# A change to a kernel

A Trainium2 kernel in raw Bass. Each change is traced through the code before it is run; then its result is given, and at the end why.

## The inputs

From the reference program:

~~~python
kernel_name = 'mk_conv_preact_d4_conv_nchw1024_r4_f8f649'
~~~

The reference program's inputs, by name, type and shape:

~~~text
x: float32 [32, 256, 14, 14]
L0_conv_w1: float32 [8, 64, 256, 1, 1]
L0_conv_w2: float32 [8, 64, 64, 3, 3]
L0_conv_w3: float32 [8, 256, 64, 1, 1]
L0_conv_r1_w: float32 [256, 8]
L0_conv_r1_b: float32 [8]
L0_conv_r2_w: float32 [64, 8]
L0_conv_r2_b: float32 [8]
L0_conv_r3_w: float32 [64, 8]
L0_conv_r3_b: float32 [8]
L0_conv_bn1_g: float32 [64]
L0_conv_bn1_b: float32 [64]
L0_conv_bn1_m: float32 [64]
L0_conv_bn1_v: float32 [64]
L0_conv_bn2_g: float32 [64]
L0_conv_bn2_b: float32 [64]
L0_conv_bn2_m: float32 [64]
L0_conv_bn2_v: float32 [64]
L0_conv_bn3_g: float32 [256]
L0_conv_bn3_b: float32 [256]
L0_conv_bn3_m: float32 [256]
L0_conv_bn3_v: float32 [256]
L1_conv_in_proj_w: float32 [768, 256]
L1_conv_in_proj_b: float32 [768]
L1_conv_dw_w: float32 [256, 1, 3]
L1_conv_dw_b: float32 [256]
L1_conv_dbc_w: float32 [34, 256]
L1_conv_dbc_b: float32 [34]
L1_conv_A_log: float32 [2, 8]
L1_conv_Dparam: float32 [2]
L1_conv_mobius: float32 [2, 4]
L1_conv_out_proj_w: float32 [256, 256]
L1_conv_out_proj_b: float32 [256]
L2_conv_conv1_w: float32 [64, 256]
L2_conv_conv1_b: float32 [64]
L2_conv_bn1_g: float32 [64]
L2_conv_bn1_b: float32 [64]
L2_conv_bn1_m: float32 [64]
L2_conv_bn1_v: float32 [64]
L2_conv_off_w: float32 [18, 64, 3, 3]
L2_conv_off_b: float32 [18]
L2_conv_dconv_w: float32 [64, 64, 3, 3]
L2_conv_dconv_b: float32 [64]
L2_conv_bn2_g: float32 [64]
L2_conv_bn2_b: float32 [64]
L2_conv_bn2_m: float32 [64]
L2_conv_bn2_v: float32 [64]
L2_conv_conv2_w: float32 [256, 64]
L2_conv_conv2_b: float32 [256]
L2_conv_bn3_g: float32 [256]
L2_conv_bn3_b: float32 [256]
L2_conv_bn3_m: float32 [256]
L2_conv_bn3_v: float32 [256]
L3_conv_w1: float32 [64, 256, 1, 1]
L3_conv_w2: float32 [64, 64, 3, 3]
L3_conv_w3: float32 [256, 64, 1, 1]
L3_conv_g1: float32 [64]
L3_conv_b1: float32 [64]
L3_conv_m1: float32 [64]
L3_conv_v1: float32 [64]
L3_conv_g2: float32 [64]
L3_conv_b2: float32 [64]
L3_conv_m2: float32 [64]
L3_conv_v2: float32 [64]
L3_conv_g3: float32 [256]
L3_conv_b3: float32 [256]
L3_conv_m3: float32 [256]
L3_conv_v3: float32 [256]
~~~

## The kernel

This version passes the check below. Parts that the changes do not touch are left out, as marked.

~~~python
from contextlib import ExitStack
import concourse.bass as bass
from concourse import mybir
ALU = mybir.AluOpType
ACT = mybir.ActivationFunctionType
AX = mybir.AxisListType
F32 = mybir.dt.float32
BATCH, CH, HW = 32, 256, 14
N = HW * HW
G = 2
GROUPS = BATCH // G
CC = CH // 128
W = G * N
MID = 64
EXPERTS = 8
TAPS = 9
HEADS, STATE = 2, 8
HD = CH // HEADS
DBC = 1 + 2 * STATE
HT = N // 2
HR = HW // 2
# ... lines 22 to 26 left out
PAD = HW + 2
XD = HD + DBC
# ... lines 29 to 31 left out
STAGES = 4
(BN_A1, BN_A2, BN_A3, BN_C1, BN_C2, BN_C3, BN_D1, BN_D2, BN_D3) = (0, 1, 2, 4, 5, 6, 8, 9, 10)
NBN = 12
ROW_A, ROW_D, ROW_MOB = 0, HEADS * STATE, HEADS * STATE + HEADS
ROW_BC = ROW_MOB + 4 * HEADS
ROW_R = [ROW_BC + EXPERTS * i for i in range(3)]
ROW_DBC = ROW_BC + 3 * EXPERTS
ROW_OFF = ROW_DBC + HEADS * DBC
ROWS = ROW_OFF + 2 * TAPS
def shape_constants():
# ... lines 42 to 47 left out
    tt = np.arange(CHUNK)
# ... lines 49 to 82 left out
    for parts in (parts98, parts128, parts_scan):
        where, at, cols = {}, 0, []
# ... lines 85 to 93 left out
    def __init__(self, sem, per=1):
        self.sem, self.per = sem, per
    def count(self, g, k=None):
        return g * self.per + (self.per if k is None else k)
class Chain:
    def __init__(self, sem, per):
        self.sem, self.per, self.at = sem, per, 0
# ... lines 101 to 103 left out
    def count(self, g, back=0):
        return g * self.per + self.at - back
    def end(self, what):
        assert self.at == self.per, (what, self.at, self.per)
        self.at = 0
class Banks:
    def __init__(self, tiles, filled, drained, fills):
        assert fills % len(tiles) == 0
        self.tiles, self.nb, self.per = tiles, len(tiles), fills // len(tiles)
        self.sems = filled, drained
    def tile(self, f):
        return self.tiles[f % self.nb]
    def filled(self, f):
        return self.sems[0][f % self.nb]
    def drained(self, f):
        return self.sems[1][f % self.nb]
    def empty(self, g, f):
# ... lines 121 to 127 stand in the diff
def step_order(stages):
    return sorted(((i + 1) / STEPS[s], -s, i) for s in stages for i in range(STEPS[s]))
# ... lines 130 to 142 left out
def build(nc, a, out, at98, at128, at_scan):
    ctx = ExitStack()
    with ctx:
        def sb(name, shape):
            return ctx.enter_context(nc.sbuf_tensor(name, shape, F32))
# ... lines 148 to 150 left out
        c128 = sb("c128", [128, a["c128"].shape[1]])
        bnp = sb("bnp", [128, 5, NBN])
# ... lines 153 to 159 stand in the diff
        w1 = sb("w1", [128, EXPERTS, CC * MID])
        w2 = sb("w2", [128, EXPERTS, 6 * MID])
# ... lines 162 to 165 left out
        cvec = sb("cvec", [128, 16])
        dbcw = sb("dbcw", [128, CC, HEADS, DBC])
# ... lines 168 to 174 stand in the diff
        d3w = sb("d3w", [MID, CH])
        def k98(name, *dims):
            lo, hi = (at98 if name in at98 else at_scan)[name]
            v = (c98 if name in at98 else c_scan)[:, lo:hi]
            if len(dims) == 2:
                v = v.rearrange("p (x y) -> p x y", x=dims[0])
# ... lines 181 to 187 left out
        Y = [sb(f"y{s}", [128, CC, G, N]) for s in range(STAGES)]
# ... lines 189 to 195 left out
        ve = [sb(f"ve{s}", [128, 4]) for s in range(STAGES)]
        rs = [sb(f"rs{s}", [128, 4]) for s in range(STAGES)]
# ... lines 198 to 202 left out
        a_w1 = sb("a_w1", [128, G, CC, MID])
        a_w2 = sb("a_w2", [128, G, 6, MID])
        a_w3 = sb("a_w3", [128, G, 128])
        a_pad = sb("a_pad", [128, G, PAD, PAD])
        a_sum = sb("a_sum", [128, 2, G])
        a_mean = sb("a_mean", [128, 2, G])
        a_h2 = sb("a_h2", [128, G, N])
# ... lines 210 to 214 left out
        b_xf = sb("b_xf", [128, CC, G, N])
# ... lines 216 to 253 left out
        b_De = sb("b_De", [HT, HEADS, CHUNK])
        PM = sb("b_pm", [HT, 2, HEADS, N])
# ... lines 256 to 262 stand in the diff
        c_te = c_df[:, :, :].rearrange("p (t b k d) v -> p t b k d v", t=2, b=G, k=TAPS)
        c_wt = sb("c_wt", [HS, 2, G, TAPS, HW, HW])
        c_wm = [sb(f"c_wm{j}", [HT, 2, N]) for j in range(2)]
# ... lines 266 to 274 stand in the diff
        s_w = c_wt[0:HT, 0, 0].rearrange("p k y x -> p (k y x)")[:, 0:1568].rearrange("p (v n) -> p v n", n=N)
        c_scan = c_wt[0:HT, 0, 1].rearrange("p k y x -> p (k y x)")[:, 0:a["c_scan"].shape[1]]
        S = c_wt[0:HT, 1, 0].rearrange("p k y x -> p (k y x)")[:, 0:HEADS * N].rearrange("p (h n) -> p h n", h=HEADS)
        s_half = sb("s_half", [128, Q8])
        s_m = sb("s_m", [128, HEADS, 4])
        bn_r = sb("bn_r", [128, NBN])
# ... lines 281 to 285 left out
        A = banks("a", [0], 9)
        B = banks("b", [2, 3, 4], 30)
        C = banks("c", [5], 7)
        CT = banks("ct", [6, 7], 26)
        D = banks("d", [1], 6)
        def sig(name, per=1):
# ... lines 292 to 300 left out
        rstd = [sig(f"rstd{s}") for s in range(STAGES)]
        normed = [sig(f"normed{s}", 4) for s in range(STAGES)]
        pads_zero = sem("pads_zero")
# ... lines 304 to 307 left out
        setup_s = sem("setup_s")
# ... lines 309 to 335 left out
        c_wt_v = sig("c_wt_by_vector", 2)
        c_wt_p = sig("c_wt_by_pool", 2)
        d_h1 = sig("d_h1_written")
        d_h2_ok = sig("d_h2_written")
# ... lines 340 to 342 left out
            return v[g] if isinstance(g, int) else v[bass.ds(g, 1)].rearrange("o p b n -> (o p) b n")
        def bilinear(tt, t, b):
# ... lines 345 to 350 stand in the diff
        loads = [(c98[:, :], a["c98"]), (c128[:, :], a["c128"]), (c_scan, a["c_scan"]), (bnp[:, :, :], a["bnp"]), (rows[:, :], a["rows"]),
                 (w1[:, :, :], a["w1"]), (r1[:, :, :], a["r1"]), (r23[:, :, :], a["r23"]),
                 (w2[:, :, :], a["w2"]), (w3[:, :, :], a["w3"]), (inw[:, :, :, :], a["inw"]), (cvec[:, :], a["cvec"]),
                 (dbcw[:, :, :, :], a["dbcw"]), (outw[:, :, :, :], a["outw"]), (c1w[:, :, :], a["c1w"]),
                 (offw[:, :, :], a["offw"]), (dcw[:, :], a["dcw"]), (c2w[:, :], a["c2w"]), (d1w[:, :, :], a["d1w"]),
                 (d2w[:, :, :], a["d2w"]), (d3w[:, :], a["d3w"])]
        ALL_IN = 16 * len(loads)
        @block.sync
        def _(sp):
            for dst, src in loads:
                sp.dma_start(dst, src).then_inc(consts_in, 16)
# ... lines 362 to 380 left out
        def _(pe):
            def mm(o, l, r, start=True, stop=True):
                return nc.tensor.matmul(o, l, r, start=start, stop=stop)
            def group_mean(s, g, bank, f, rhs, ready):
                pe.wait_ge(ready.sem, ready.count(g))
                pe.wait_ge(bank.drained(f), bank.empty(g, f))
                t = bank.tile(f)
                mm(t[:, 0:4], k128("group"), rhs).then_inc(bank.filled(f), 1)
            def route(g, bank, f, mean, ws, b0):
                pe.wait_ge(bank.drained(f), bank.empty(g, f))
                t = bank.tile(f)
                for b in range(G):
                    o = t[:, b * EXPERTS:(b + 1) * EXPERTS]
                    for j, w in enumerate(ws):
                        m = mean[j][:, b:b + 1]
# ... lines 396 to 405 stand in the diff
                    group_mean(0, g, A, 0, mv[0][:, :, 0], stats[0])
                if i == 2:
                    group_mean(0, g, A, 1, dq[0][:, :], spread[0])
                if i == 3:
                    pe.wait_ge(a_md_ok.sem, a_md_ok.count(g))
                    route(g, A, 2, [a_md[:, 2 * c:2 * c + 2] for c in range(CC)],
                          [r1[:, c, :] for c in range(CC)], ROW_R[0])
                if i == 5:
# ... lines 414 to 425 stand in the diff
                if i == 8:
# ... lines 427 to 437 stand in the diff
                if i == 10:
                    pe.wait_ge(a_mix.sem, a_mix.count(g, 3))
                    pe.wait_ge(A.drained(5), A.full(g, 5))
                    for m in range(CC):
                        pe.wait_ge(A.drained(7 + m), A.empty(g, 7 + m))
                        t = A.tile(7 + m)
# ... lines 444 to 446 left out
                        last.then_inc(A.filled(7 + m), 1)
            def stage1(i, g):
# ... lines 449 to 452 left out
                if i == 4:
                    pe.wait_ge(normed[1].sem, normed[1].count(g))
                    for m in range(6):
                        pe.wait_ge(B.drained(2 + m), B.empty(g, 2 + m))
# ... lines 457 to 460 left out
                if i == 6:
                    pe.wait_ge(b_xf_ok.sem, b_xf_ok.count(g))
                    for k, (tt, b) in enumerate([(tt, b) for tt in range(2) for b in range(G)]):
                        pe.wait_ge(B.drained(8 + k), B.empty(g, 8 + k))
                        t = B.tile(8 + k)
# ... lines 466 to 476 stand in the diff
                    pe.wait_ge(B.drained(10), B.full(g, 10))
                    pe.wait_ge(B.drained(11), B.full(g, 11))
                    for k, (tt, b) in enumerate([(tt, b) for tt in range(2) for b in range(G)]):
                        pe.wait_ge(B.drained(12 + k), B.empty(g, 12 + k))
# ... lines 481 to 486 left out
                if i == 9:
                    pe.wait_ge(b_rd.sem, b_rd.count(g))
                    pe.wait_ge(B.drained(16), B.empty(g, 16))
# ... lines 490 to 493 left out
                    for b in range(G):
                        pe.wait_ge(B.drained(17 + b), B.empty(g, 17 + b))
# ... lines 496 to 503 left out
                    for k in range(2):
                        pe.wait_ge(B.drained(19 + k), B.empty(g, 19 + k))
# ... lines 506 to 509 left out
                if i == 10:
                    pe.wait_ge(b_cr_ok.sem, b_cr_ok.count(g))
                    for b in range(G):
                        pe.wait_ge(B.drained(21 + b), B.empty(g, 21 + b))
# ... lines 514 to 532 left out
                if i == 12:
# ... lines 534 to 537 left out
                    for tt in range(2):
                        pe.wait_ge(B.drained(24 + tt), B.empty(g, 24 + tt))
# ... lines 540 to 548 left out
                if i == 13:
                    pe.wait_ge(B.drained(24), B.full(g, 24))
                    pe.wait_ge(B.drained(25), B.full(g, 25))
                    for h in range(HEADS):
                        pe.wait_ge(B.drained(26 + h), B.empty(g, 26 + h))
# ... lines 554 to 559 left out
                if i == 15:
                    pe.wait_ge(b_y2_ok.sem, b_y2_ok.count(g))
                    for m in range(CC):
                        pe.wait_ge(B.drained(28 + m), B.empty(g, 28 + m))
# ... lines 564 to 567 left out
            def stage2(i, g):
                if i == 1:
                    group_mean(2, g, C, 0, mv[2][:, :, 0], stats[2])
                if i == 2:
                    group_mean(2, g, C, 1, dq[2][:, :], spread[2])
# ... lines 573 to 582 stand in the diff
                    t = C.tile(3)
                    for tt in range(2):
                        for b in range(G):
                            o = t[0:HS, (2 * tt + b) * 2 * TAPS:(2 * tt + b + 1) * 2 * TAPS]
                            for j in range(6):
                                at = (b * PAD + 2 * (j // 3) + HR * tt) * PAD + j % 3
                                mm(o, c_flat[:, at:at + HS], offw[:, j, :], start=(j == 0), stop=False)
                            last = mm(o, ones[0:1, 0:HS], rows[0:1, ROW_OFF:ROW_OFF + 2 * TAPS], start=False)
                    last.then_inc(C.filled(3), 1)
                if i == 5:
                    for k in range(8):
                        tt, b, h = k // 4, k // 2 % 2, k % 2
# ... lines 595 to 607 stand in the diff
                            for n in range(2):
                                src = c_wt[:, n, b, tap, HR * m:HR * (m + 1), :].rearrange("p y x -> p (y x)")
# ... lines 610 to 638 stand in the diff
                        pe.wait_ge(C.drained(5 + m), C.empty(g, 5 + m))
                        t = C.tile(5 + m)
                        mm(t[:, 0:W], c2w[:, m * 128:(m + 1) * 128], c_v[:, :]).then_inc(C.filled(5 + m), 1)
            def stage3(i, g):
                if i == 1:
                    group_mean(3, g, D, 0, mv[3][:, :, 0], stats[3])
                if i == 2:
                    group_mean(3, g, D, 1, dq[3][:, :], spread[3])
# ... lines 647 to 663 stand in the diff
                        pe.wait_ge(D.drained(4 + m), D.empty(g, 4 + m))
                        t = D.tile(4 + m)
                        mm(t[:, 0:W], d3w[:, m * 128:(m + 1) * 128], d_h2[:, :]).then_inc(D.filled(4 + m), 1)
            pe.wait_ge(consts_in, ALL_IN)
            pe.wait_ge(pads_zero, 1)
            mm(ps[0][:, 0:ROW_BC], ones[0:1, :], rows[0:1, 0:ROW_BC]).then_inc(setup_pe, 1)
            pe.wait_ge(setup, 1)
# ... lines 671 to 679 left out
        def _(act):
            def fn(o, i, f, **kw):
                return nc.scalar.activation(o, i, f, **kw)
            def halves(g, bank, f, pad, j, sums=None):
                act.wait_ge(bank.filled(f), bank.full(g, f))
                t = bank.tile(f)
# ... lines 686 to 695 stand in the diff
                    act.wait_ge(A.filled(f), A.full(g, f))
                    t = A.tile(f)
                    fn(a_e[:, :], t[:, 0:G * EXPERTS], ACT.Tanh, scale=0.5).then_inc(A.drained(f), 1)
                if i == 3:
                    half_tanh(2)
                if i == 5:
                    halves(g, A, 3, a_pad, BN_A1, a_sum[:, 0, :])
                if i == 6:
                    half_tanh(4)
                if i == 8:
# ... lines 706 to 716 stand in the diff
                if i == 10:
                    for m in range(CC):
                        act.wait_ge(A.drained(7 + m), A.full(g, 7 + m))
                        fn(a_u[:, m, :], a_t[:, m, :], ACT.Relu, bias=bn_b[:, BN_A3 + m:BN_A3 + m + 1])\
                            .then_inc(a_u_ok.sem, 1)
            def stage1(i, g):
                if i == 4:
                    for m in range(6):
# ... lines 725 to 730 left out
                        fn(o, t[:, 0:W].rearrange("p (b n) -> p b n", b=G), ACT.Silu,
                                     bias=cvec[:, m:m + 1]).then_inc(B.drained(2 + m), 1)
                if i == 5:
                    act.wait_ge(B.drained(6), B.full(g, 6))
                    act.wait_ge(B.drained(7), B.full(g, 7))
                    fn(b_gate[:, :, :], b_gate[:, :, :], ACT.Silu).then_inc(b_gate_ok.sem, 1)
                    act.wait_ge(b_dw.sem, b_dw.count(g))
                    fn(b_xf[:, :, :, :], b_xf[:, :, :, :], ACT.Silu).then_inc(b_xf_ok.sem, 1)
                if i in (6, 7):
                    f, dst = ((8, XT), (12, XP))[i - 6]
                    for k in (0, 2):
                        act.wait_ge(B.filled(f + k), B.full(g, f + k))
                        t = B.tile(f + k)
                        fn(dst[:, k // 2, k % 2, :, :],
                                     t[0:HT, 0:HEADS * XD].rearrange("p (h x) -> p h x", h=HEADS), ACT.Copy).then_inc(B.drained(f + k), 1)
                if i == 8:
# ... lines 747 to 750 left out
                    fn(b_ab[:, :].unsqueeze(2), x, ACT.Abs, scale=LOG2E).then_inc(b_abs.sem, 1)
                    act.wait_ge(b_u_ok.sem, b_u_ok.count(g))
                    fn(b_ln[:, :], b_u[:, :], ACT.Ln).then_inc(b_l.sem, 1)
                if i == 9:
                    for b in range(G):
                        act.wait_ge(B.filled(17 + b), B.full(g, 17 + b))
                        t = B.tile(17 + b)
                        fn(RE[:, 2 * b:2 * b + 2, :].rearrange("p h n -> p (h n)"), t[0:CS, 0:W], ACT.Exp,
                                     scale=-1.0).then_inc(B.drained(17 + b), 1)
                    act.wait_ge(B.drained(16), B.full(g, 16))
                    fn(EE[:, :, :, :], AD[:, :, :, :], ACT.Exp, scale=-1.0).then_inc(b_ee.sem, 1)
                if i == 11:
                    act.wait_ge(B.filled(23), B.full(g, 23))
                    t = B.tile(23)
                    fn(US[:, :, :].rearrange("p j d -> p (j d)"), t[0:CS, 0:4 * HD], ACT.Copy).then_inc(B.drained(23), 1)
                if i == 12:
                    act.wait_ge(B.filled(24), B.full(g, 24))
                    t = B.tile(24)
                    fn(YT[:, 0, :, :, 0:HD].rearrange("p b h d -> p (b h) d"),
                                 t[0:HT, 0:4 * HD].rearrange("p (j d) -> p j d", d=HD), ACT.Copy).then_inc(B.drained(24), 1)
                if i == 15:
                    for m in range(CC):
                        act.wait_ge(B.filled(28 + m), B.full(g, 28 + m))
                        t = B.tile(28 + m)
                        fn(b_o[:, m, :], t[:, 0:W], ACT.Silu, bias=cvec[:, 14 + m:15 + m]).then_inc(B.drained(28 + m), 1)
            def scale_shift(s, g):
                act.wait_ge(norm_shift[s].sem, norm_shift[s].count(g))
                for c in range(CC):
                    for b in range(G):
                        j = 2 * c + b
                        fn(Y[s][:, c, b, :], X[s][:, c, b, :], ACT.Identity, scale=rs[s][:, j:j + 1],
                           bias=gs[s][:, j:j + 1]).then_inc(normed[s].sem, 1)
            def stage2(i, g):
                if i == 3:
# ... lines 785 to 792 stand in the diff
                    fn(c_ab[:, :, :], c_df[:, :, :], ACT.Abs).then_inc(c_ab_ok.sem, 1)
                    act.wait_ge(c_ab_ok.sem, c_ab_ok.count(g))
                    fn(c_df[:, :, :], c_ab[:, :, :], ACT.Relu,
                       bias=1.0, scale=-1.0).then_inc(c_te_ok.sem, 1)
                if i == 5:
                    for k in range(0, 8, 2):
                        act.wait_ge(CT.filled(k), CT.full(g, k))
                        t = CT.tile(k)
# ... lines 801 to 816 stand in the diff
                        j = BN_C3 + m
                        fn(c_o[:, m, :], t[:, 0:W], ACT.Relu, scale=bn_s[:, j:j + 1],
                                     bias=bn_b[:, j:j + 1]).then_inc(C.drained(5 + m), 1)
            def stage3(i, g):
                if i == 3:
# ... lines 822 to 832 stand in the diff
                        act.wait_ge(D.filled(4 + m), D.full(g, 4 + m))
                        t = D.tile(4 + m)
                        fn(d_sq3[:, m, :], t[:, 0:W], ACT.Square, bias=1.0).then_inc(D.drained(4 + m), 1)
            act.wait_ge(setup_r, 1)
            fn(b_A[:, :], rowb[:, ROW_A:ROW_A + HEADS * STATE], ACT.Exp).then_inc(setup_a, 1)
            act.wait_ge(setup, 2)
            act.wait_ge(pads_zero, NZERO)
            for_rounds(act, [stage0, stage1, stage2, stage3])
        @block.gpsimd
        def _(pool):
            def tt(o, x, y, op):
                return nc.gpsimd.tensor_tensor(out=o, in0=x, in1=y, op=op)
# ... lines 845 to 851 stand in the diff
                    ins.then_inc(x_done[s].sem, 1)
            def stage0(i, g):
                rstd_of(0, i, g, A)
# ... lines 855 to 860 left out
            def stage1(i, g):
                rstd_of(1, i, g, B)
                if i == 8:
                    pool.wait_ge(b_abs.sem, b_abs.count(g))
                    tt(b_ex[:, :], s_half[0:HT, :], b_ab[:, :], ALU.pow).then_inc(b_e.sem, 1)
# ... lines 866 to 893 left out
            def stage2(i, g):
                rstd_of(2, i, g, C)
                if i == 6:
                    pool.wait_ge(c_te_ok.sem, c_te_ok.count(g))
                    for t in range(2):
                        bilinear(tt, t, 1).then_inc(c_wt_p.sem, 1)
                if i == 11:
                    pool.wait_ge(x_done[4].sem, x_done[4].count(g, 0))
                    for m in range(CC):
                        pool.wait_ge(C.drained(5 + m), C.full(g, 5 + m))
                        add_input(3, g, m, c_o[:, m, :], X[2][:, m, :, :])
# ... lines 905 to 918 stand in the diff
            for_rounds(pool, [stage0, stage1, stage2, stage3])
        @block.vector
        def _(v):
            def tt(o, x, y, op):
                return nc.vector.tensor_tensor(out=o, in0=x, in1=y, op=op)
            def ts(o, x, s1, s2, op0, op1=None):
                if op1 is None:
                    return nc.vector.tensor_scalar(o, x, s1, None, op0)
                return nc.vector.tensor_scalar(o, x, s1, s2, op0, op1)
# ... lines 928 to 930 left out
            def norm(s, i, g, bank, ready):
                ch = chains[s]
                if i == 0:
# ... lines 934 to 938 left out
                    tt(mv[s][:, :, 1], st[s][:, :, 2], st[s][:, :, 5], ALU.add).then_inc(ch.sem, ch.step())
                    tt(mv[s][:, :, 0], st[s][:, :, 1], st[s][:, :, 4], ALU.add).then_inc(stats[s].sem, 1)
                if i == 1:
# ... lines 942 to 950 left out
                    tt(ve[s][:, :], dd[s][:, :, 0], dd[s][:, :, 1], ALU.add).then_inc(ch.sem, ch.step())
# ... lines 952 to 954 left out
                if i == 2:
                    v.wait_ge(bank.filled(1), bank.full(g, 1))
                    t = bank.tile(1)
                    ts(ve[s][:, :], t[:, 0:4], GN_EPS, None, ALU.add).then_inc(bank.drained(1), 1)
                if i == 3 and s >= 2:
                    v.wait_ge(rstd[s].sem, rstd[s].count(g))
                    stt(gs[s][:, :], gm[s][:, :], -1.0, rs[s][:, :], ALU.mult, ALU.mult)\
                        .then_inc(norm_shift[s].sem, 1)
                elif i == 3:
                    v.wait_ge(rstd[s].sem, rstd[s].count(g))
# ... lines 965 to 1013 left out
            def stage1(i, g):
# ... lines 1015 to 1085 left out
                if i == 10:
# ... lines 1087 to 1106 left out
                    tt(MC3[:, :, :].rearrange("p (r h) t -> p r (h t)", h=HEADS),
                              MC2[:, :, :].rearrange("p (r h) t -> p r (h t)", h=HEADS),
                              b_De[:, :, :].rearrange("p h t -> p (h t)").unsqueeze(1)
                              .to_broadcast([HT, 4, HEADS * CHUNK]), ALU.add).then_inc(ch.sem, ch.step())
# ... lines 1111 to 1122 left out
                if i == 12:
                    v.wait_ge(B.filled(25), B.full(g, 25))
                    t = B.tile(25)
                    nc.vector.tensor_copy(YT[:, 1, :, :, 0:HD].rearrange("p b h d -> p (b h) d"),
                                                   t[0:HT, 0:4 * HD].rearrange("p (j d) -> p j d", d=HD)).then_inc(B.drained(25), 1)
                if i == 13:
                    v.wait_ge(b_gate_ok.sem, b_gate_ok.count(g))
                    for h in range(HEADS):
                        v.wait_ge(B.filled(26 + h), B.full(g, 26 + h))
                        t = B.tile(26 + h)
                        tt(b_y1[:, h, :], b_gate[:, h, :], t[:, 0:W], ALU.mult).then_inc(B.drained(26 + h), 1)
            def stage2(i, g):
                norm(2, i, g, C, x_done[2])
                if i == 4:
                    v.wait_ge(C.filled(3), C.full(g, 3))
                    t = C.tile(3)
                    J = 2 * TAPS
                    tt(c_py[:, :, :].rearrange("p (m b) j -> p m b j", b=G),
                                 t[0:HS, 0:4 * J].rearrange("p (m b j) -> p m b j", m=2, b=G),
                                 k128("grid")[0:HS].rearrange("p (m j) -> p m j", m=2).unsqueeze(2)
                                 .to_broadcast([HS, 2, G, J]), ALU.add).then_inc(C.drained(3), 1)
                    v.wait_ge(C.drained(3), C.full(g, 3))
                    tt(c_df[:, :, :], c_py[:, :, :].rearrange("p q j -> p (q j)").unsqueeze(2)
                       .to_broadcast([HS, 4 * J, HW]),
                       k128("iota14")[0:HS].unsqueeze(1).to_broadcast([HS, 4 * J, HW]), ALU.subtract).then_inc(c_df_ok.sem, 1)
                if i == 5:
                    for k in range(1, 8, 2):
                        v.wait_ge(CT.filled(k), CT.full(g, k))
                        t = CT.tile(k)
                        w = TAPS * MID // 2
                        nc.vector.tensor_copy(c_z[:, k // 4, k // 2 % 2, w:2 * w], t[0:HT, 0:w]).then_inc(CT.drained(k), 1)
                if i == 6:
                    v.wait_ge(c_te_ok.sem, c_te_ok.count(g))
# ... lines 1156 to 1181 stand in the diff
                        j = BN_D3 + m
                        stt(d_t[:, m, :], d_sq3[:, m, :], bn_s[:, j:j + 1],
                                   Y[3][:, m].rearrange("p b n -> p (b n)"), ALU.mult, ALU.add).then_inc(ch.sem, ch.step())
                        v.wait_ge(ch.sem, ch.count(g))
                        ins = stt(OUT[:, m].rearrange("p b n -> p (b n)"), d_t[:, m, :], bn_b[:, j:j + 1],
# ... lines 1187 to 1194 left out
            ts(bn_t[:, :], bnp[:, 3, :], BN_EPS, None, ALU.add).then_inc(setup_p, 1)
# ... lines 1196 to 1199 left out
            v.wait_ge(setup_s, 1)
# ... lines 1201 to 1209 left out
            ts(s_a[:, 6:8], s_a[:, 2:4], 0.001, None, ALU.max).then_inc(setup_p, 1)
            v.wait_ge(setup_s, 2)
# ... lines 1212 to 1258 left out
def kernel(**inputs):
# ... lines 1260 to 1263 left out
    def halves(x):
        return np.concatenate([x, x], 0)
# ... lines 1266 to 1273 left out
    def bn_columns(names):
        cols = np.zeros((128, NBN), np.float32)
# ... lines 1276 to 1290 left out
    arrays = {
# ... lines 1292 to 1302 left out
        "inw": chan(f["L1_conv_in_proj_w"].T).reshape(128, CC, 6, 128),
        "cvec": np.concatenate([f["L1_conv_in_proj_b"].reshape(6, 128).T, chan(f["L1_conv_dw_w"]).reshape(128, 6),
                                f["L1_conv_dw_b"].reshape(CC, 128).T, f["L1_conv_out_proj_b"].reshape(CC, 128).T], 1),
        "dbcw": chan(f["L1_conv_dbc_w"].T).reshape(128, CC, HEADS, DBC),
# ... lines 1307 to 1313 stand in the diff
        "d3w": f["L3_conv_w3"].reshape(CH, MID).T,
    }
    nc = bacc.Bacc("TRN2", target_bir_lowering=False, num_devices=1)
    args = {}
    for name, x in arrays.items():
        arrays[name] = x = np.ascontiguousarray(x)
        args[name] = nc.dram_tensor(f"in_{name}", x.shape, F32, kind="ExternalInput").ap()
    out = nc.dram_tensor("out_0", (BATCH, CH, N), F32, kind="ExternalOutput").ap()
# ... lines 1322 to 1324 left out
~~~

## The check

Each version is built for the chip and then run in the instruction-level simulator with its race detector on. The run must end, and the outputs must be finite and agree with the reference within bounds. A version can fail by a data race, a semaphore race, a deadlock, NaN or inf, wrong values, a read of memory that it has not written, or a refusal by the build. The simulator fills memory that was never written with NaN and refuses most reads of bytes that still belong to an earlier tile.

## Change 1, to the kernel above

~~~diff
--- before.py
+++ after.py
@@ -121,7 +121,7 @@
         return g * self.per + f // self.nb
     def full(self, g, f):
         return self.empty(g, f) + 1
-UNITS = [range(0, 5), range(5, 9), range(9, 14), range(14, 18)]
+UNITS = [range(0, 3), range(3, 5), range(5, 7), range(7, 9)]
 STEPS = (11, 16, 12, 7)
 VECTOR_STEPS = (57, 26, 8, 10)
 NZERO = 7
@@ -153,7 +153,7 @@
         bn_s = sb("bn_s", [128, NBN])
         bn_b = sb("bn_b", [128, NBN])
         bn_t = sb("bn_t", [128, NBN])
-        half = sb("half", [128, NBN])
+        root = sb("root", [128, NBN])
         rows = sb("rows", [1, ROWS])
         ones = sb("ones", [1, 128])
         rowb = sb("rowb", [128, ROW_BC])
@@ -168,7 +168,7 @@
         outw = sb("outw", [128, CC, 2, 128])
         c1w = sb("c1w", [128, CC, MID])
         offw = sb("offw", [128, 6, 2 * TAPS])
-        dcw = sb("dcw", [MID, TAPS * MID])
+        dcw = sb("dcw", [128, TAPS * MID])
         c2w = sb("c2w", [MID, CH])
         d1w = sb("d1w", [128, CC, MID])
         d2w = sb("d2w", [128, 6, MID])
@@ -256,7 +256,7 @@
         PT = sb("b_pt", [HT, 2, HEADS, N])
         c_flat = sb("c_pad", [128, G * PAD * PAD + PAD])
         c_pad = c_flat[:, 0:G * PAD * PAD].rearrange("p (b y x) -> p b y x", b=G, y=PAD)
-        c_h = sb("c_h", [MID, G, N])
+        c_h = sb("c_h", [128, N])
         c_py = sb("c_py", [HS, 4, 2 * TAPS])
         c_df = sb("c_df", [HS, 4 * 2 * TAPS, HW])
         c_ab = c_df
@@ -266,9 +266,10 @@
         c_z = sb("c_z", [HT, 2, G, TAPS * MID])
         c_v = sb("c_v", [MID, W])
         c_o = sb("c_o", [128, CC, W])
-        d_sq = sb("d_sq", [MID, W])
+        d_sq = sb("d_sq", [128, N])
         d_pad = sb("d_pad", [128, G, PAD, PAD])
-        d_sq2 = d_h2 = sb("d_h2", [MID, W])
+        d_sq2 = sb("d_sq2", [128, N])
+        d_h2 = sb("d_h2", [MID, W])
         d_sq3 = OUT[:, :, :, :].rearrange("p c b n -> p c (b n)")
         d_t = d_sq3
         s_a = sb("s_a", [128, 16])
@@ -345,6 +346,8 @@
             te = c_te[:, t, b]
             return tt(c_wt[:, t, b], te[:, :, 0, :].unsqueeze(3).to_broadcast([HS, TAPS, HW, HW]),
                       te[:, :, 1, :].unsqueeze(2).to_broadcast([HS, TAPS, HW, HW]), ALU.mult)
+        def half(b):
+            return slice(b * MID, (b + 1) * MID)
         def in_rows(t):
             return t[0:HT, 0:4 * HS].rearrange("p (r x) -> p r x", x=PAD)[:, :, 0:HW]
         block = ctx.enter_context(nc.Block())
@@ -396,10 +399,17 @@
                         mm(o, m.to_broadcast([m.shape[0], 128]), w, start=(j == 0), stop=False)
                     last = mm(o, ones[0:1, :], rows[0:1, b0:b0 + EXPERTS], start=False)
                 last.then_inc(bank.filled(f), 1)
-            def conv3x3(o, wt, pad):
+            def conv3x3(t, wt, pad):
                 for j in range(6):
                     dy, dx = 2 * (j // 3), j % 3
-                    last = mm(o, wt(j), pad(dy, dx), start=(j == 0), stop=(j == 5))
+                    for b in range(G):
+                        last = mm(t[half(b), 0:N], wt(b, j), pad[:, b, dy:dy + HW, dx:dx + HW],
+                                  start=(j == 0), stop=(j == 5))
+                return last
+            def conv1x1(t, wt, y):
+                for c in range(CC):
+                    for b in range(G):
+                        last = mm(t[half(b), 0:N], wt(b, c), y[:, c, b, :], start=(c == 0), stop=(c == CC - 1))
                 return last
             def stage0(i, g):
                 if i == 1:
@@ -414,12 +424,7 @@
                     pe.wait_ge(a_mix.sem, a_mix.count(g, 1))
                     pe.wait_ge(normed[0].sem, normed[0].count(g))
                     pe.wait_ge(A.drained(3), A.empty(g, 3))
-                    t = A.tile(3)
-                    for b in range(G):
-                        for c in range(CC):
-                            last = mm(t[0:MID, b * N:(b + 1) * N], a_w1[:, b, c, :], Y[0][:, c, b, :],
-                                      start=(c == 0), stop=(c == CC - 1))
-                    last.then_inc(A.filled(3), 1)
+                    conv1x1(A.tile(3), lambda b, c: a_w1[:, b, c, :], Y[0]).then_inc(A.filled(3), 1)
                 if i == 6:
                     pe.wait_ge(a_mn.sem, a_mn.count(g, 1))
                     route(g, A, 4, [a_mean[0:MID, 0, :]], [r23[:, 0, :]], ROW_R[1])
@@ -427,11 +432,7 @@
                     pe.wait_ge(a_mix.sem, a_mix.count(g, 2))
                     pe.wait_ge(A.drained(3), A.full(g, 3))
                     pe.wait_ge(A.drained(5), A.empty(g, 5))
-                    t = A.tile(5)
-                    for b in range(G):
-                        last = conv3x3(t[0:MID, b * N:(b + 1) * N], lambda j: a_w2[:, b, j, :],
-                                       lambda dy, dx: a_pad[:, b, dy:dy + HW, dx:dx + HW])
-                    last.then_inc(A.filled(5), 1)
+                    conv3x3(A.tile(5), lambda b, j: a_w2[:, b, j, :], a_pad).then_inc(A.filled(5), 1)
                 if i == 9:
                     pe.wait_ge(a_mn.sem, a_mn.count(g, 2))
                     route(g, A, 6, [a_mean[0:MID, 1, :]], [r23[:, 1, :]], ROW_R[2])
@@ -466,11 +467,11 @@
                         cols = slice(tt * HT, (tt + 1) * HT)
                         for h in range(HEADS):
                             nc.tensor.transpose(t[0:HT, h * XD:h * XD + HD], b_xf[:, h, b, cols], ident)
-                            o = t[0:HT, h * XD + HD:(h + 1) * XD]
-                            for c in range(CC):
-                                mm(o, b_xf[:, c, b, cols], dbcw[:, c, h, :], start=(c == 0), stop=False)
-                            last = mm(o, ones[0:1, 0:HT],
-                                      rows[0:1, ROW_DBC + h * DBC:ROW_DBC + (h + 1) * DBC], start=False)
+                        o = t[0:HT, 0:HEADS * XD].rearrange("p (h x) -> p h x", h=HEADS)[:, :, HD:XD]
+                        for c in range(CC):
+                            mm(o, b_xf[:, c, b, cols], dbcw[:, c, :, :], start=(c == 0), stop=False)
+                        last = mm(o, ones[0:1, 0:HT], rows[0:1, ROW_DBC:ROW_DBC + HEADS * DBC]
+                                  .rearrange("p (h x) -> p h x", h=HEADS), start=False)
                         last.then_inc(B.filled(8 + k), 1)
                 if i == 7:
                     pe.wait_ge(B.drained(9), B.full(g, 9))
@@ -573,10 +574,7 @@
                 if i == 3:
                     pe.wait_ge(normed[2].sem, normed[2].count(g))
                     pe.wait_ge(C.drained(2), C.empty(g, 2))
-                    t = C.tile(2)
-                    for c in range(CC):
-                        last = mm(t[0:MID, 0:W], c1w[:, c, :], Y[2][:, c, :, :], start=(c == 0), stop=(c == CC - 1))
-                    last.then_inc(C.filled(2), 1)
+                    conv1x1(C.tile(2), lambda b, c: c1w[:, c, :], Y[2]).then_inc(C.filled(2), 1)
                 if i == 4:
                     pe.wait_ge(C.drained(2), C.full(g, 2))
                     pe.wait_ge(C.drained(3), C.empty(g, 3))
@@ -595,13 +593,12 @@
                         pe.wait_ge(CT.drained(k), CT.empty(g, k))
                         t = CT.tile(k)
                         w = TAPS * MID // 2
-                        last = mm(t[0:HT, 0:w], c_h[:, b, tt * HT:(tt + 1) * HT],
-                                  dcw[:, h * w:(h + 1) * w])
+                        last = mm(t[0:HT, 0:w], c_h[half(b), tt * HT:(tt + 1) * HT],
+                                  dcw[half(b), h * w:(h + 1) * w])
                         last.then_inc(CT.filled(k), 1)
                 if i in (7, 8, 9, 10):
-                    units = UNITS[i - 7]
                     def turn(k):
-                        b, tap = k // TAPS, k % TAPS
+                        b, tap = k % G, k // G
                         pe.wait_ge(CT.drained(8 + k), CT.empty(g, 8 + k))
                         t = CT.tile(8 + k)
                         for m in range(2):
@@ -610,29 +607,29 @@
                                 last = nc.tensor.transpose(t[0:HT, (2 * m + n) * HS:(2 * m + n + 1) * HS], src,
                                                            ident[0:HS, 0:HS])
                         last.then_inc(CT.filled(8 + k), 1)
-                    def add(k):
-                        b, tap = k // TAPS, k % TAPS
-                        pe.wait_ge(CT.drained(8 + k), CT.full(g, 8 + k))
+                    def add(tap):
+                        for b in range(G):
+                            pe.wait_ge(CT.drained(8 + G * tap + b), CT.full(g, 8 + G * tap + b))
                         t = C.tile(4)
                         for m in range(2):
-                            last = mm(t[0:MID, b * N:(b + 1) * N], c_z[:, m, b, tap * MID:(tap + 1) * MID],
-                                      c_wm[k % 2][:, m, :], start=(tap == 0 and m == 0), stop=(tap == TAPS - 1 and m == 1))
+                            for b in range(G):
+                                last = mm(t[half(b), 0:N], c_z[:, m, b, tap * MID:(tap + 1) * MID],
+                                          c_wm[b][:, m, :], start=(tap == 0 and m == 0),
+                                          stop=(tap == TAPS - 1 and m == 1))
                         return last
-                    if i == 7:
-                        pe.wait_ge(CT.drained(6), CT.full(g, 6))
-                        pe.wait_ge(CT.drained(7), CT.full(g, 7))
-                        pe.wait_ge(C.drained(4), C.empty(g, 4))
-                    for k in units:
-                        if k in (0, TAPS):
-                            if k == 0:
-                                pe.wait_ge(c_wt_v.sem, c_wt_v.count(g))
-                            else:
-                                pe.wait_ge(c_wt_p.sem, c_wt_p.count(g))
-                        turn(k)
-                        if k:
-                            add(k - 1)
+                    for tap in UNITS[i - 7]:
+                        if tap == 0:
+                            pe.wait_ge(CT.drained(6), CT.full(g, 6))
+                            pe.wait_ge(CT.drained(7), CT.full(g, 7))
+                            pe.wait_ge(C.drained(4), C.empty(g, 4))
+                            pe.wait_ge(c_wt_v.sem, c_wt_v.count(g))
+                            pe.wait_ge(c_wt_p.sem, c_wt_p.count(g))
+                        else:
+                            add(tap - 1)
+                        for b in range(G):
+                            turn(G * tap + b)
                     if i == 10:
-                        add(17).then_inc(C.filled(4), 1)
+                        add(TAPS - 1).then_inc(C.filled(4), 1)
                 if i == 11:
                     pe.wait_ge(C.drained(4), C.full(g, 4))
                     for m in range(CC):
@@ -647,17 +644,11 @@
                 if i == 3:
                     pe.wait_ge(normed[3].sem, normed[3].count(g))
                     pe.wait_ge(D.drained(2), D.empty(g, 2))
-                    t = D.tile(2)
-                    for c in range(CC):
-                        last = mm(t[0:MID, 0:W], d1w[:, c, :], Y[3][:, c, :, :], start=(c == 0), stop=(c == CC - 1))
-                    last.then_inc(D.filled(2), 1)
+                    conv1x1(D.tile(2), lambda b, c: d1w[:, c, :], Y[3]).then_inc(D.filled(2), 1)
                 if i == 4:
                     pe.wait_ge(d_h1.sem, d_h1.count(g))
                     pe.wait_ge(D.drained(3), D.empty(g, 3))
-                    t = D.tile(3)
-                    last = conv3x3(t[0:MID, 0:W], lambda j: d2w[:, j, :],
-                                   lambda dy, dx: d_pad[:, :, dy:dy + HW, dx:dx + HW])
-                    last.then_inc(D.filled(3), 1)
+                    conv3x3(D.tile(3), lambda b, j: d2w[:, j, :], d_pad).then_inc(D.filled(3), 1)
                 if i == 6:
                     pe.wait_ge(d_h2_ok.sem, d_h2_ok.count(g))
                     for m in range(CC):
@@ -686,10 +677,10 @@
                 for b in range(G):
                     for h in range(2):
                         part, r0 = slice(h * MID, (h + 1) * MID), 1 - h
-                        src = t[0:MID, b * N:(b + 1) * N].rearrange("p (y x) -> p y x", x=HW)
+                        src = t[half(b), 0:N].rearrange("p (y x) -> p y x", x=HW)
                         kw = {} if sums is None or h else {"accum_out": sums[0:MID, b:b + 1]}
-                        last = fn(pad[part, b, r0:r0 + HW, 1:1 + HW], src, ACT.Relu, scale=bn_s[0:MID, j:j + 1],
-                                  bias=bn_b[0:MID, j:j + 1], **kw)
+                        last = fn(pad[part, b, r0:r0 + HW, 1:1 + HW], src, ACT.Relu, scale=bn_s[half(b), j:j + 1],
+                                  bias=bn_b[half(b), j:j + 1], **kw)
                 last.then_inc(bank.drained(f), 1)
             def stage0(i, g):
                 def half_tanh(f):
@@ -706,11 +697,11 @@
                     act.wait_ge(A.filled(5), A.full(g, 5))
                     t = A.tile(5)
                     for b in range(G):
-                        fn(a_h2[0:MID, b, :], t[0:MID, b * N:(b + 1) * N], ACT.Relu,
-                           scale=bn_s[0:MID, BN_A2:BN_A2 + 1], bias=bn_b[0:MID, BN_A2:BN_A2 + 1],
+                        fn(a_h2[0:MID, b, :], t[half(b), 0:N], ACT.Relu,
+                           scale=bn_s[half(b), BN_A2:BN_A2 + 1], bias=bn_b[half(b), BN_A2:BN_A2 + 1],
                            accum_out=a_sum[0:MID, 1, b:b + 1])
-                    last = fn(a_h2[MID:128, :, :].rearrange("p b n -> p (b n)"), t[0:MID, 0:W], ACT.Relu,
-                              scale=bn_s[0:MID, BN_A2:BN_A2 + 1], bias=bn_b[0:MID, BN_A2:BN_A2 + 1])
+                        last = fn(a_h2[MID:128, b, :], t[half(b), 0:N], ACT.Relu,
+                                  scale=bn_s[half(b), BN_A2:BN_A2 + 1], bias=bn_b[half(b), BN_A2:BN_A2 + 1])
                     last.then_inc(A.drained(5), 1)
                 if i == 9:
                     half_tanh(6)
@@ -785,8 +776,7 @@
                     scale_shift(2, g)
                     act.wait_ge(C.filled(2), C.full(g, 2))
                     t = C.tile(2)
-                    fn(c_h[:, :, :].rearrange("p b n -> p (b n)"), t[0:MID, 0:W], ACT.Relu,
-                       scale=bn_s[0:MID, BN_C1:BN_C1 + 1], bias=bn_b[0:MID, BN_C1:BN_C1 + 1])
+                    fn(c_h[:, :], t[:, 0:N], ACT.Relu, scale=bn_s[:, BN_C1:BN_C1 + 1], bias=bn_b[:, BN_C1:BN_C1 + 1])
                     halves(g, C, 2, c_pad, BN_C1)
                 if i == 4:
                     act.wait_ge(c_df_ok.sem, c_df_ok.count(g))
@@ -801,16 +791,18 @@
                         w = TAPS * MID // 2
                         fn(c_z[:, k // 4, k // 2 % 2, 0:w], t[0:HT, 0:w], ACT.Copy).then_inc(CT.drained(k), 1)
                 if i in (7, 8, 9, 10):
-                    for k in (k for k in UNITS[i - 7] if k % 3 < 2):
+                    for k in (G * tap for tap in UNITS[i - 7]):
                         act.wait_ge(CT.filled(8 + k), CT.full(g, 8 + k))
                         t = CT.tile(8 + k)
-                        fn(c_wm[k % 2][:, :, :].rearrange("p m (y x) -> p (m y) x", x=HW), in_rows(t),
+                        fn(c_wm[k % G][:, :, :].rearrange("p m (y x) -> p (m y) x", x=HW), in_rows(t),
                                       ACT.Copy).then_inc(CT.drained(8 + k), 1)
                 if i == 11:
                     act.wait_ge(C.filled(4), C.full(g, 4))
                     t = C.tile(4)
-                    fn(c_v[:, :], t[0:MID, 0:W], ACT.Identity, scale=bn_s[0:MID, BN_C2:BN_C2 + 1],
-                                 bias=bn_b[0:MID, BN_C2:BN_C2 + 1]).then_inc(C.drained(4), 1)
+                    for b in range(G):
+                        last = fn(c_v[:, b * N:(b + 1) * N], t[half(b), 0:N], ACT.Identity,
+                                  scale=bn_s[half(b), BN_C2:BN_C2 + 1], bias=bn_b[half(b), BN_C2:BN_C2 + 1])
+                    last.then_inc(C.drained(4), 1)
                     for m in range(CC):
                         act.wait_ge(C.filled(5 + m), C.full(g, 5 + m))
                         t = C.tile(5 + m)
@@ -822,11 +814,11 @@
                     scale_shift(3, g)
                     act.wait_ge(D.filled(2), D.full(g, 2))
                     t = D.tile(2)
-                    fn(d_sq[:, :], t[0:MID, 0:W], ACT.Square, bias=1.0).then_inc(D.drained(2), 1)
+                    fn(d_sq[:, :], t[:, 0:N], ACT.Square, bias=1.0).then_inc(D.drained(2), 1)
                 if i == 5:
                     act.wait_ge(D.filled(3), D.full(g, 3))
                     t = D.tile(3)
-                    fn(d_sq2[:, :], t[0:MID, 0:W], ACT.Square, bias=1.0).then_inc(D.drained(3), 1)
+                    fn(d_sq2[:, :], t[:, 0:N], ACT.Square, bias=1.0).then_inc(D.drained(3), 1)
                 if i == 6:
                     act.wait_ge(out_stored.sem, out_stored.count(g, 0))
                     for m in range(CC):
@@ -845,7 +837,7 @@
             def rstd_of(s, i, g, bank):
                 if i == 2:
                     pool.wait_ge(bank.drained(1), bank.full(g, 1))
-                    tt(rs[s][:, :], ve[s][:, :], half[:, 0:4], ALU.pow).then_inc(rstd[s].sem, 1)
+                    tt(rs[s][:, :], ve[s][:, :], root[:, 0:4], ALU.pow).then_inc(rstd[s].sem, 1)
             def add_input(s, g, m, x, y):
                 ins = tt(X[s][:, m, :, :].rearrange("p b n -> p (b n)"), x, y.rearrange("p b n -> p (b n)"), ALU.add)
                 if m == CC - 1:
@@ -905,14 +897,14 @@
             def stage3(i, g):
                 rstd_of(3, i, g, D)
             nc.gpsimd.memset(ones[:, :], 1.0).then_inc(pads_zero, 1)
-            nc.gpsimd.memset(half[:, :], -0.5).then_inc(pads_zero, 1)
+            nc.gpsimd.memset(root[:, :], -0.5).then_inc(pads_zero, 1)
             nc.gpsimd.memset(s_half[:, :], 0.5).then_inc(pads_zero, 1)
             for t in (a_pad[:, :, :, :], c_flat[:, :], d_pad[:, :, :, :]):
                 nc.gpsimd.memset(t, 0.0).then_inc(pads_zero, 1)
             nc.gpsimd.memset(b_xc[:, :, :, :], 0.0).then_inc(pads_zero, 1)
             pool.wait_ge(pads_zero, NZERO)
             pool.wait_ge(setup_p, 1)
-            tt(bn_r[:, :], bn_t[:, :], half[:, :], ALU.pow).then_inc(setup_s, 1)
+            tt(bn_r[:, :], bn_t[:, :], root[:, :], ALU.pow).then_inc(setup_s, 1)
             pool.wait_ge(setup_p, 2)
             tt(s_a[:, 8:10], s_a[:, 6:8], s_half[:, 0:2], ALU.pow).then_inc(setup_s, 1)
             pool.wait_ge(setup, 2)
@@ -1156,26 +1148,30 @@
                     for t in range(2):
                         bilinear(tt, t, 0).then_inc(c_wt_v.sem, 1)
                 if i in (7, 8, 9, 10):
-                    for k in (k for k in UNITS[i - 7] if k % 3 == 2):
+                    for k in (G * tap + 1 for tap in UNITS[i - 7]):
                         v.wait_ge(CT.filled(8 + k), CT.full(g, 8 + k))
                         t = CT.tile(8 + k)
-                        nc.vector.tensor_copy(c_wm[k % 2][:, :, :].rearrange("p m (y x) -> p (m y) x", x=HW),
+                        nc.vector.tensor_copy(c_wm[k % G][:, :, :].rearrange("p m (y x) -> p (m y) x", x=HW),
                                                          in_rows(t)).then_inc(CT.drained(8 + k), 1)
             def stage3(i, g):
                 ch = chains[3]
                 norm(3, i, g, D, x_done[3])
                 if i == 3:
                     v.wait_ge(D.drained(2), D.full(g, 2))
-                    for h in range(2):
-                        part, r0 = slice(h * MID, (h + 1) * MID), 1 - h
-                        last = ts(d_pad[part, :, r0:r0 + HW, 1:1 + HW],
-                                  d_sq[:, :].rearrange("p (b y x) -> p b y x", b=G, x=HW),
-                                  bn_s[0:MID, BN_D1:BN_D1 + 1], bn_b[0:MID, BN_D1:BN_D1 + 1], ALU.mult, ALU.add)
+                    for b in range(G):
+                        for h in range(2):
+                            part, r0 = slice(h * MID, (h + 1) * MID), 1 - h
+                            last = ts(d_pad[part, b, r0:r0 + HW, 1:1 + HW],
+                                      d_sq[half(b), :].rearrange("p (y x) -> p y x", x=HW),
+                                      bn_s[half(b), BN_D1:BN_D1 + 1], bn_b[half(b), BN_D1:BN_D1 + 1],
+                                      ALU.mult, ALU.add)
                     last.then_inc(d_h1.sem, 1)
                 if i == 5:
                     v.wait_ge(D.drained(3), D.full(g, 3))
-                    ts(d_h2[:, :], d_sq2[:, :], bn_s[0:MID, BN_D2:BN_D2 + 1], bn_b[0:MID, BN_D2:BN_D2 + 1],
-                       ALU.mult, ALU.add).then_inc(d_h2_ok.sem, 1)
+                    for b in range(G):
+                        last = ts(d_h2[:, b * N:(b + 1) * N], d_sq2[half(b), :], bn_s[half(b), BN_D2:BN_D2 + 1],
+                                  bn_b[half(b), BN_D2:BN_D2 + 1], ALU.mult, ALU.add)
+                    last.then_inc(d_h2_ok.sem, 1)
                 if i == 6:
                     for m in range(CC):
                         v.wait_ge(D.drained(4 + m), D.full(g, 4 + m))
@@ -1307,7 +1303,7 @@
         "outw": chan(f["L1_conv_out_proj_w"].T).reshape(128, CC, 2, 128),
         "c1w": chan(f["L2_conv_conv1_w"].T),
         "offw": taps(f["L2_conv_off_w"]),
-        "dcw": f["L2_conv_dconv_w"].reshape(MID, MID, TAPS).transpose(1, 2, 0).reshape(MID, TAPS * MID),
+        "dcw": halves(f["L2_conv_dconv_w"].reshape(MID, MID, TAPS).transpose(1, 2, 0).reshape(MID, TAPS * MID)),
         "c2w": f["L2_conv_conv2_w"].T,
         "d1w": chan(f["L3_conv_w1"].reshape(MID, CH).T),
         "d2w": taps(f["L3_conv_w2"]),
~~~

### Trace

1. The diff, hunk by hunk:
 - `UNITS` counts 9 taps instead of 18 units.
 - The tensor `half` is renamed `root`, and a function `half(b)` is added.
 - `dcw` becomes 128 partitions, `c_h` and `d_sq` become [128, N], and `d_sq2` is parted from `d_h2`.
 - `conv3x3` and new `conv1x1` write image b to `t[half(b), 0:N]` (A fills 3 and 5, C 2, D 2 and 3).
 - The dbc matmuls of B fills 8..11 cover both heads with a strided output.
 - The `dcw` matmuls read `half(b)` rows.
 - `turn`/`add` are reordered as k = 2*tap + b, with `c_wm[b]`; the `c_wt_p` wait moves to tap 0.
 - ACT and Vector readers follow the halves. ACT takes even k, Vector odd k.
 - Host `dcw` is duplicated by `halves`.

2. `UNITS`: ranges 0..2, 3..4, 5..6, 7..8 cover taps 0..8 once. Fills 8+2*tap+b run 8..25, and CT has 26, 13 per bank. No fill is missed or doubled.

3. Names: every printed use of the old tensor (`rs` pow, memset, `bn_r`) now says `root`. The memset still increments `pads_zero`, so `NZERO` 7 still counts ones, root, s_half, three pads and `b_xc`. No printed use indexes the function.

4. Space: `c_h` and `d_sq` each shrink from 392 to 196 floats per partition, and `d_sq2` adds 196. `dcw` grows only in partitions, which were reserved anyway. The net is 784 bytes less.

5. Does interleaving two accumulations in one bank destroy a partial sum? `conv1x1` issues (c0,b0,start), (c0,b1,start), (c1,b0), (c1,b1). The second start clears written bits in the same 2 KiB bank. The Trainium skill's PSUM page says the clearing covers only the 32-partition quadrants that the matmul writes. b=0 writes partitions 0..63 (quadrants 0,1), b=1 writes 64..127 (quadrants 2,3). The first sum survives. `conv3x3` has j=0..5 with the same split. In `add`, the tap 0, m=0 pair starts both halves and 17 further matmuls per half accumulate. All these use K=128 or K=98 from partition 0, so no two row tiles meet in the bank. The increment rides on the last matmul, and the skill's TensorE page says MATMULs complete in program order.

6. dbc: XD = 128+17 = 145, so the tile holds 290 columns. Both transposes now come first, at columns 0..127 and 145..272. The output view selects 128..144 and 273..289, 34 columns, matching `dbcw[:, c, :, :]` as [128,2,17] and the row slice as [1,2,17]. c=0 with start clears bits, not the transposed data; nothing later accumulates on those columns. c=1 and the bias find their 34 bits set. The fill is complete before `B.filled(8 + k)`.

7. Does the `dcw` product at row 64 collide? k=0,1 are b=0 in banks 6,7; k=2,3 are b=1 in banks 6,7. `CT.empty(g,2)` is 13g+1, so k=2 waits for the drain of fill 0 in its bank. Both operands start at partition 64 and have 64 rows. `c_h[:, :]` comes from `t[:, 0:N]`, all 128 partitions filled by `conv1x1`. The activation precedes `halves`, whose last instruction raises `C.drained(2)`; PE waits for that at i=4. Host `halves` supplies rows 64..127 of `dcw`. Those bytes are there.

8. The tap loop, tap 0: PE waits both `c_wt` semaphores, then turn(0) writes bank 6 and turn(1) bank 7. ACT copies bank 6 to `c_wm[0]`, Vector bank 7 to `c_wm[1]`. Tap 1: add(0) waits drained fills 8 and 9, at 13g+5 each, then reads both buffers; turn(2) and turn(3) follow. Can ACT overwrite `c_wm[0]` while add(0) reads it? ACT waits filled fill 10, raised by a transpose that PE issued after add(0), and PE completes in order. Tap 3 opens i=8 with add(2) the same way. Tap 8 is fills 24 and 25; add(8) waits 13g+13 on both and raises `C.filled(4)`. ACT and Vector read different banks. Each CT drained semaphore has one incrementing engine, for the first eight fills too.

9. Does the earlier `c_wt_p` wait close a cycle? Pool produces it at stage-2 step 6 after `c_te_ok`, which ACT raises at step 4. Neither needs PE's step 7. `step_order` puts step 6 before step 7. The round driver itself is left out; the printed dependencies contain no cycle. For the next group, `bilinear` overwrites `c_wt` only after `c_te_ok`, through `c_df_ok` and `C.filled(3)`, which PE raises after this group's transposes.

10. Readers of halves: `halves` reads `t[half(b), 0:N]` with scalars at `half(b)`, and writes both pad halves; b=0 and b=1 sums go to separate columns of `a_sum`. `a_h2` gets four writes, lower and upper for each image, before the drain. `c_v` gets columns 0..195 and 196..391, and the second raises `C.drained(4)`. Vector's `ts` has one tensor input, with input and scalars in one quadrant.

11. Stage 3 reuse: `d_sq2` for g+1 is written after `D.filled(3)`, which follows `d_h1` of g+1, queued on Vector behind the `d_sq2` reads of g. `d_h2` for g+1 waits `D.drained(3)`, behind `D.filled(3)`, behind PE's step-6 reads of g. `d_pad` is rewritten only after `D.drained(2)` of g+1, which follows PE's earlier convolution. These orders hold; both squared buffers have all partitions filled.

12. Are `bn_s[64:128]` and `bn_b[64:128]` right for the 64-channel columns? Earlier code read only 0..63 of these. The bytes exist, since `bnp` is loaded as 128 rows, so no NaN from absence. Whether the values repeat rows 0..63 depends on the body of `bn_columns`, which is left out. The helper `halves` stood there before this change and duplicates exactly such vectors, though its earlier use is not printed. Nothing printed contradicts duplication; if it were absent, image 1 would come out wrong.

13. The printed lines show no failure on any schedule. The riskiest shown access is the paired accumulation in one bank, closed by the quadrant-wise clearing of `start=(c == 0)` on `t[half(b), 0:N]`. The residual doubt is the upper half of the batch-norm columns, which would give wrong values. The forecast is a pass.

Verdict before the run: it passes the check (chance of passing: 82 in 100).

### Result

The version passed the check.

## Why change 1 passed

A near version failed with a data race:

~~~text
PsumBankConflict: PSUM bank conflict (core 0): PE WRITE(ps5) and the earlier PE WRITE(ps5) both use PSUM bank 5, partitions 0-31, and nothing orders them: the earlier instruction is PE instruction #470 and engine PE is only synchronized with PE instructions through #469. PSUM collision: two Tensor Engine matmuls from different row tiles (stationary operands at SBUF partitions 0 and 64, tiling mode 64x128) write the same PSUM bank quadrant (partitions 0-127 and 0-127) without ordering. The PE array runs different row tiles of one tiling mode concurrently; on trn2 this is NRT error 1004 (PSUM_COLLISION) at 4 or more fp32 columns per matmul and silently wrong sums at 1-2 columns.
[cut]
~~~

From that version to this one (the hunks that bear on the fault; one other is left out):

~~~diff
--- before.py
+++ after.py
@@ -170,8 +170,8 @@
         offw = sb("offw", [128, 6, 2 * TAPS])
         dcw = sb("dcw", [128, TAPS * MID])
-        c2w = sb("c2w", [128, CH])
+        c2w = sb("c2w", [MID, CH])
         d1w = sb("d1w", [128, CC, MID])
         d2w = sb("d2w", [128, 6, MID])
-        d3w = sb("d3w", [128, CH])
+        d3w = sb("d3w", [MID, CH])
         def k98(name, *dims):
             lo, hi = (at98 if name in at98 else at_scan)[name]
@@ -265,9 +265,10 @@
         c_wm = [sb(f"c_wm{j}", [HT, 2, N]) for j in range(2)]
         c_z = sb("c_z", [HT, 2, G, TAPS * MID])
-        c_v = sb("c_v", [128, N])
+        c_v = sb("c_v", [MID, W])
         c_o = sb("c_o", [128, CC, W])
         d_sq = sb("d_sq", [128, N])
         d_pad = sb("d_pad", [128, G, PAD, PAD])
-        d_sq2 = d_h2 = sb("d_h2", [128, N])
+        d_sq2 = sb("d_sq2", [128, N])
+        d_h2 = sb("d_h2", [MID, W])
         d_sq3 = OUT[:, :, :, :].rearrange("p c b n -> p c (b n)")
         d_t = d_sq3
@@ -410,8 +411,4 @@
                     for b in range(G):
                         last = mm(t[half(b), 0:N], wt(b, c), y[:, c, b, :], start=(c == 0), stop=(c == CC - 1))
-                return last
-            def expand(t, w, m, y):
-                for b in range(G):
-                    last = mm(t[:, b * N:(b + 1) * N], w[half(b), m * 128:(m + 1) * 128], y[half(b), :])
                 return last
             def stage0(i, g):
@@ -639,5 +636,5 @@
                         pe.wait_ge(C.drained(5 + m), C.empty(g, 5 + m))
                         t = C.tile(5 + m)
-                        expand(t, c2w, m, c_v).then_inc(C.filled(5 + m), 1)
+                        mm(t[:, 0:W], c2w[:, m * 128:(m + 1) * 128], c_v[:, :]).then_inc(C.filled(5 + m), 1)
             def stage3(i, g):
                 if i == 1:
@@ -658,5 +655,5 @@
                         pe.wait_ge(D.drained(4 + m), D.empty(g, 4 + m))
                         t = D.tile(4 + m)
-                        expand(t, d3w, m, d_h2).then_inc(D.filled(4 + m), 1)
+                        mm(t[:, 0:W], d3w[:, m * 128:(m + 1) * 128], d_h2[:, :]).then_inc(D.filled(4 + m), 1)
             pe.wait_ge(consts_in, ALL_IN)
             pe.wait_ge(pads_zero, 1)
@@ -803,6 +800,8 @@
                     act.wait_ge(C.filled(4), C.full(g, 4))
                     t = C.tile(4)
-                    fn(c_v[:, :], t[:, 0:N], ACT.Identity, scale=bn_s[:, BN_C2:BN_C2 + 1],
-                       bias=bn_b[:, BN_C2:BN_C2 + 1]).then_inc(C.drained(4), 1)
+                    for b in range(G):
+                        last = fn(c_v[:, b * N:(b + 1) * N], t[half(b), 0:N], ACT.Identity,
+                                  scale=bn_s[half(b), BN_C2:BN_C2 + 1], bias=bn_b[half(b), BN_C2:BN_C2 + 1])
+                    last.then_inc(C.drained(4), 1)
                     for m in range(CC):
                         act.wait_ge(C.filled(5 + m), C.full(g, 5 + m))
@@ -1170,6 +1169,8 @@
                 if i == 5:
                     v.wait_ge(D.drained(3), D.full(g, 3))
-                    ts(d_h2[:, :], d_sq2[:, :], bn_s[:, BN_D2:BN_D2 + 1], bn_b[:, BN_D2:BN_D2 + 1],
-                       ALU.mult, ALU.add).then_inc(d_h2_ok.sem, 1)
+                    for b in range(G):
+                        last = ts(d_h2[:, b * N:(b + 1) * N], d_sq2[half(b), :], bn_s[half(b), BN_D2:BN_D2 + 1],
+                                  bn_b[half(b), BN_D2:BN_D2 + 1], ALU.mult, ALU.add)
+                    last.then_inc(d_h2_ok.sem, 1)
                 if i == 6:
                     for m in range(CC):
~~~

Change 1 packs the two images into partition halves of one PSUM bank. The place that could most easily break is the next expanding matmul, which needs 64 input channels for both images. The near version left image 1 at rows 64..127: `expand` multiplied `w[half(b), m * 128:(m + 1) * 128]` by `y[half(b), :]` into `t[:, b * N:(b + 1) * N]`. Stationary rows 0 and 64 are different row tiles, yet both wrote all four quadrants of one bank in disjoint columns. The message reports exactly this in ps5, the bank of C, with tiling mode 64x128; the pair is the two `c2w` matmuls of one fill, since no other printed write to that bank has its stationary operand at row 64 and the two fills are parted by `pe.wait_ge(C.drained(5 + m), C.empty(g, 5 + m))`. The printed part of the message does not name the same form with `d3w` in bank 1.

The rule, in the message and on the Trainium skill's PSUM page, is that different row tiles of one tiling mode may not write one bank and quadrant unordered.

Here ACT gathers both images with `c_v[:, b * N:(b + 1) * N]`, and one `mm(t[:, 0:W], c2w[:, m * 128:(m + 1) * 128], c_v[:, :])` runs on rows 0..63; Vector gathers `d_h2` in the same way for `d3w`. The row-64 matmuls with `dcw[half(b), h * w:(h + 1) * w]` meet row-0 ones only in different banks, or after `pe.wait_ge(CT.drained(k), CT.empty(g, k))`. The paired convolutions use row tiles from partition 0 and disjoint quadrants.

On a chip. No chip run of this version is shown, and a pass in the simulator leaves that open.

The trace in hindsight. The forecast was right. Steps 5 and 7 decided it: step 5 found quadrant-separate sums with no second row tile in the bank, and step 7 found the row-64 `dcw` matmuls separated by bank or by the drain wait, 13g+1 for fill 2. The gathers into `c_v` and `d_h2`, which the near version lacked, were followed in steps 10 and 11 for coverage and order, but not for the row tile of the matmul that reads them. Step 12 rested on the left-out body of `bn_columns`; the pass settles that rows 64..127 hold usable values. Step 9 left the round driver unseen; the pass settles that no deadlock occurs in the simulator.

To carry over. When a change packs two images into partition halves, follow each half to the matmul that consumes it: stationary operands at rows 0 and 64, in one tiling mode, must not write the same PSUM bank and quadrant without a wait or an explicit drain between them, even in disjoint columns.
